# A change to a kernel

A Trainium2 kernel in raw Bass. Each change is traced through the code before it is run; then its result is given, and at the end why.

## The inputs

From the reference program:

~~~python
kernel_name = 'mk_seq_preln_d1_jaxref_r4_00af31'
~~~

The reference program's inputs, by name, type and shape:

~~~text
L0_attn_x: float32 [4, 2048, 256]
L0_attn_Wq: float32 [256, 256]
L0_attn_bq: float32 [256]
L0_attn_Wk: float32 [256, 256]
L0_attn_bk: float32 [256]
L0_attn_Wv: float32 [256, 256]
L0_attn_bv: float32 [256]
L0_attn_Wo: float32 [256, 256]
L0_attn_bo: float32 [256]
L0_ffn_W_r: float32 [256, 256]
L0_ffn_W_k: float32 [256, 256]
L0_ffn_W_v: float32 [256, 256]
L0_ffn_mu_r: float32 [256]
L0_ffn_mu_k: float32 [256]
~~~

## The kernel

This version passes the check below. Parts that the changes do not touch are left out, as marked.

~~~python
from contextlib import ExitStack
import concourse.bass as bass
from concourse import mybir
F32 = mybir.dt.float32
BF16 = mybir.dt.bfloat16
I32 = mybir.dt.int32
ALU = mybir.AluOpType
ACT = mybir.ActivationFunctionType
AX = mybir.AxisListType
P = 128
B, N, C, H = 4, 2048, 256, 16
D = C // H
KH = C // P
TB = 512
TT = TB // P
BLOCKS = B * N // TB
BPB = N // TB
G = 4
UNITS = B * H // G
QB = N // TB
ITS = UNITS * QB
CH = N // P
KB = N // TB
PARTS = 3
PAIRS = ((0, 0), (1, 0), (2, 0), (0, 1), (1, 1), (0, 2))
SR = len(PAIRS) * D
MR = SR + PARTS
QRING = 4
SCALE = float(D) ** 0.5
EPS = 1e-5
RSQRT_SEED = float(0x5F3759DF)
DMA = 16
class Steps:
    CREDIT = 2
    def __init__(self, sem, names):
        self.sem, self.names = sem, names
    def start(self, eng):
        eng.sem_inc(self.sem, self.CREDIT * len(self.names))
    def done(self, ins):
        ins.then_inc(self.sem, 1)
    def done_alone(self, eng):
        eng.sem_inc(self.sem, 1)
    def value(self, block, name):
        return (block + self.CREDIT) * len(self.names) + self.names.index(name) + 1
    def wait(self, eng, block, name):
        eng.wait_ge(self.sem, self.value(block, name))
LN_STEPS = ([f"stats{t}" for t in range(TT)] + ["all stats"] + [f"meanvar{t}" for t in range(TT)] +
            ["eps", "shift", "seed"] + [f"newton{n}{s}" for n in range(3) for s in "abc"] +
            [f"norm{t}" for t in range(TT)])
def settle(eng, sem):
    eng.sem_inc(sem, 1)
# ... lines 52 to 65 left out
    last = "seed"
# ... lines 67 to 70 left out
        steps.done(dve.scalar_tensor_tensor(out=z, in0=t, scalar=-0.5, in1=ve, op0=ALU.mult, op1=ALU.mult))
        steps.wait(dve, blk, f"newton{n}b")
        steps.done(dve.scalar_tensor_tensor(out=y, in0=z, scalar=1.5, in1=y, op0=ALU.add, op1=ALU.mult))
        last = f"newton{n}c"
# ... lines 75 to 83 left out
def stage_project(nc, psum, x, wqT, wkT, wvT, bq, bk, q_d, k_d, v_d):
    with ExitStack() as ctx:
        def sb(name, shape, dt):
            return ctx.enter_context(nc.sbuf_tensor(name, shape, dt))
        def sem(name):
            return ctx.enter_context(nc.semaphore(name))
        ident = sb("p_ident", [P, P], F32)
# ... lines 91 to 114 left out
        PER_SLOT = 4 + 4
        x_v = x.rearrange("b (m t p) c -> (b m) p t c", p=P, t=TT)
        block = ctx.enter_context(nc.Block())
# ... lines 118 to 153 left out
        def _(pool):
            make_identity(pool, ident, s_id)
        @block.vector
        def _(dve):
            ln.start(dve)
            spl.start(dve)
            def norm(blk, s, turn):
                dve.wait_ge(s_x[s], DMA * (turn + 1))
                layernorm(dve, ln, blk, x_sb[s], xn[s], stats, mv, work)
            def pair(turn, last):
                for s in range(2):
                    blk = turn * 2 + s
                    if not (last and s):
                        norm(blk + 1, 1 - s, turn + s)
                    for j, (n, h) in enumerate(jobs):
                        av.wait(dve, blk, f"part0_{n}{h}")
                        spl.done(dve.tensor_tensor(rest[s][:, j, :], full[s][:, j, :],
                                                   parts[s][:, j, 0, :], ALU.subtract))
                        spl.wait(dve, blk, f"rest_{n}{h}")
                        spl.done(dve.tensor_copy(parts[s][:, j, 1, :], rest[s][:, j, :]))
                        spl.wait(dve, blk, f"part1_{n}{h}")
                        spl.done(dve.tensor_tensor(parts[s][:, j, 2, :], rest[s][:, j, :],
                                                   parts[s][:, j, 1, :], ALU.subtract))
            norm(0, 0, 0)
            with dve.Fori(0, BLOCKS // 2 - 1) as turn:
                pair(turn, False)
            pair(BLOCKS // 2 - 1, True)
# ... lines 181 to 186 left out
            def turned(blk, s):
                ln.wait(te, blk, f"norm{TT - 1}")
                for h in range(KH):
                    for t in range(TT):
                        m = te.transpose(psum[:, h, t * P:(t + 1) * P], xn[s][:, t, h * P:(h + 1) * P],
                                         ident[:, :])
                    pt.done(m)
# ... lines 194 to 221 left out
            def keep_turned(blk, s):
                for h in range(KH):
                    pt.wait(ac, blk, f"turned{h}")
                    act.done(ac.copy(xnT[s][:, h, :], psum[:, h, :]))
# ... lines 226 to 245 left out
def stage_attend(nc, psum, q_d, k_d, v_d, num_d, den_d):
    LEAD = CH + 4
    AHEAD = LEAD - CH
    ST, O, SP, TR = 0, 4, 5, 7
    with ExitStack() as ctx:
        def sb(name, shape, dt):
            return ctx.enter_context(nc.sbuf_tensor(name, shape, dt))
        def sem(name):
            return ctx.enter_context(nc.semaphore(name))
        ks = sb("a_ks", [MR, 2, G, N], BF16)
        qs = sb("a_qs", [MR, QRING, G * TB], BF16)
# ... lines 257 to 260 left out
        ident = sb("a_ident", [P, P], BF16)
        mx = sb("a_mx", [P, G * TT, KB], F32)
        m = sb("a_m", [P, G * TT], F32)
        m_rest = sb("a_mrest", [P, G * TT], F32)
        m_parts = sb("a_mparts", [P, PARTS, G * TT], BF16)
        m_rows = sb("a_mrows", [PARTS * G * TT, P], BF16)
# ... lines 267 to 274 left out
        s_sp = sem("a_s_sp")
        s_mx = sem("a_s_mx")
        s_ch = sem("a_s_ch")
        s_mt = sem("a_s_mt")
        s_mc = sem("a_s_mc")
        s_mr = sem("a_s_mr")
        s_pv = sem("a_s_pv")
        s_oe = sem("a_s_oe")
        s_out = sem("a_s_out")
        s_te, s_sp_gate = sem("a_s_te"), sem("a_s_gate")
        K_INC, Q_INC, V_INC = DMA * len(PAIRS), DMA * len(PAIRS), DMA
        M_INC, OUT_INC = DMA * PARTS, DMA * 2 * G
        CHAIN = 5
        block = ctx.enter_context(nc.Block())
        @block.sync
        def _(sp):
            def load_k(piece):
                dst = ks[:, (piece // G) % 2, piece % G, :]
                for r, (_, a) in enumerate(PAIRS):
                    sp.dma_start(dst[r * D:(r + 1) * D, :],
                                 k_d[piece // H, (piece // (H // KH)) % KH, a,
                                     bass.ds((piece % (H // KH)) * D, D), :]).then_inc(s_k, DMA)
# ... lines 297 to 305 left out
                sp.dma_start(v_in[:, (piece // G) % 2, bass.ds(c, CH // G), :],
                             v_d[piece // G, :, bass.ds(c, CH // G), :]).then_inc(s_v, DMA)
            def rows(it):
                sp.wait_ge(s_mc, it + 1)
                settle(sp, s_sp_gate)
                for a in range(PARTS):
                    sp.dma_start(qs[SR + a:SR + a + 1, it % QRING, :].rearrange("o (n p) -> o n p", p=P),
                                 m_rows[a * G * TT:(a + 1) * G * TT, :]).then_inc(s_mr, DMA)
# ... lines 314 to 321 left out
            def body(it, k, q):
                sp.wait_ge(s_st, it * 2 * CH + 1)
                sp.wait_ge(s_vc, it * CH + CH)
                settle(sp, s_sp_gate)
                if k:
                    load_k(it + G)
                    load_v(it + G)
                else:
                    sp.sem_inc(s_k, K_INC)
                    sp.sem_inc(s_v, V_INC)
                if q:
                    load_q(it + QRING - 1)
                else:
                    sp.sem_inc(s_q, Q_INC)
                if not isinstance(it, int) or it + 1 < ITS:
                    rows(it + 1)
                sp.wait_ge(s_k, K_INC * (it + G + 1))
                settle(sp, s_sp_gate)
                sp.wait_ge(s_v, V_INC * (it + G + 1))
                settle(sp, s_sp_gate)
                sp.wait_ge(s_q, Q_INC * (it + QRING))
                settle(sp, s_sp_gate)
                out(it)
            sp.sem_inc(s_out, DMA)
            for n in range(G):
                load_k(n)
                if n < QRING - 1:
                    load_q(n)
# ... lines 350 to 359 left out
        def _(pool):
            make_identity(pool, ident, s_id)
            pool.wait_ge(s_id, 2)
            pool.memset(v_st[:, :, :, :], 0.0).then_inc(s_one, 1)
            pool.wait_ge(s_one, 1)
            pool.memset(v_st[:, :, :, D:D + 1], 1.0).then_inc(s_one, 1)
            for u in range(2):
                pool.wait_ge(s_one, 2 + u)
                pool.memset(ks[SR:MR, u, :, :], 1.0).then_inc(s_one, 1)
            pool.wait_ge(s_one, 4)
            def copy_v(it, c):
                pool.tensor_copy(v_st[:, c, :, 0:D],
                                 v_in[:, (it // QB) % 2, c, :].rearrange("p (g d) -> p g d", g=G)
                                 ).then_inc(s_vc, 1)
            pool.wait_ge(s_v, V_INC * G)
            for c in range(CH):
                copy_v(0, c)
            with pool.Fori(0, ITS - 1) as it:
                for c in range(CH):
                    if c in (0, CH - CH // G):
                        pool.wait_ge(s_v, V_INC * (it + G + (c > 0)))
                    pool.wait_ge(s_pv, it * CH + c + 3)
                    copy_v(it + 1, c)
        @block.scalar
        def _(ac):
            ac.sem_inc(s_exp, 2)
            ac.sem_inc(s_oe, 1)
            with ac.Fori(0, ITS) as it:
                for c in range(CH):
                    ac.wait_ge(s_pv, it * CH + c + 1)
                    for half in range(2):
                        ac.wait_ge(s_st, it * 2 * CH + 2 * c + half + 1)
                        ac.activation(p_sb[:, c % 2, 2 * half:2 * half + 2, :],
                                      psum[:, ST + 2 * half:ST + 2 * half + 2, :], ACT.Exp,
                                      scale=SCALE).then_inc(s_exp, 1)
                ac.wait_ge(s_pv, it * CH + CH + 2)
                ac.wait_ge(s_out, it * OUT_INC + DMA)
                ac.copy(o_sb[:, :], psum[:, O, :]).then_inc(s_oe, 1)
        def stream(it, c):
            late = c >= CH - AHEAD
            return it + 1 + late, (c + AHEAD) % CH, (LEAD + CH * it + c) * KB
        @block.vector
        def _(dve):
            def reduce(pair, tile):
                for kb in range(KB):
                    dve.wait_ge(s_sp, tile + kb + 1)
                    dve.tensor_reduce(mx[:, pair, kb:kb + 1], psum[:, SP + kb % 2, :], AX.X, ALU.max
                                      ).then_inc(s_mx, 1)
            def chain(blk, tiles):
                dve.wait_ge(s_mx, tiles)
                dve.tensor_reduce(m[:, :], mx[:, :, :], AX.X, ALU.max).then_inc(s_ch, 1)
                dve.wait_ge(s_ch, blk * CHAIN + 1)
                dve.wait_ge(s_mt, blk) if not isinstance(blk, int) or blk else None
                dve.tensor_scalar(m_parts[:, 0, :], m[:, :], -1.0, None, ALU.mult).then_inc(s_ch, 1)
                dve.wait_ge(s_ch, blk * CHAIN + 2)
                dve.scalar_tensor_tensor(out=m_rest[:, :], in0=m[:, :], scalar=-1.0, in1=m_parts[:, 0, :],
                                         op0=ALU.mult, op1=ALU.subtract).then_inc(s_ch, 1)
                dve.wait_ge(s_ch, blk * CHAIN + 3)
                dve.tensor_copy(m_parts[:, 1, :], m_rest[:, :]).then_inc(s_ch, 1)
                dve.wait_ge(s_ch, blk * CHAIN + 4)
                dve.tensor_tensor(m_parts[:, 2, :], m_rest[:, :], m_parts[:, 1, :], ALU.subtract
                                  ).then_inc(s_ch, 1)
            def keep_rows(blk):
                dve.wait_ge(s_mt, blk + 1)
                dve.wait_ge(s_mr, M_INC * blk) if not isinstance(blk, int) or blk else None
                dve.tensor_copy(m_rows[:, :], psum[0:PARTS * G * TT, TR, 0:P // 2].bitcast(BF16)
                                ).then_inc(s_mc, 1)
            def body(it, steps):
                for c in steps:
                    blk, pair, tile = stream(it, c)
                    reduce(pair, tile)
                    if pair == CH - 1:
                        chain(blk, tile + KB)
                    if pair == 1 and c:
                        keep_rows(it + 1)
            for pair in range(CH):
                reduce(pair, pair * KB)
            chain(0, CH * KB)
            keep_rows(0)
            for pair in range(AHEAD):
                reduce(pair, (CH + pair) * KB)
            with dve.Fori(0, ITS - 2) as it:
                body(it, range(CH))
            body(ITS - 2, range(CH - AHEAD))
            keep_rows(ITS - 1)
        @block.tensor
        def _(te):
            def scores(it, c, half):
                te.wait_ge(s_exp, it * 2 * CH + 2 * c + half + 1)
                for g in range(2 * half, 2 * half + 2):
                    mm = te.matmul(psum[:, ST + g, :], ks[0:MR, (it // QB) % 2, g, c * P:(c + 1) * P],
                                   qs[0:MR, it % QRING, g * TB:(g + 1) * TB], start=True, stop=True)
                mm.then_inc(s_st, 1)
            def peak(blk, pair, tile, kbs):
                for kb in kbs:
                    te.wait_ge(s_mx, tile + kb - 1) if not isinstance(tile, int) or tile + kb > 1 else None
                    te.matmul(psum[:, SP + kb % 2, :], qs[0:SR, blk % QRING, pair * P:(pair + 1) * P],
                              ks[0:SR, (blk // QB) % 2, pair // TT, kb * TB:(kb + 1) * TB],
                              start=True, stop=True).then_inc(s_sp, 1)
            def turn(blk):
                te.wait_ge(s_ch, CHAIN * (blk + 1))
                te.wait_ge(s_mc, blk) if not isinstance(blk, int) or blk else None
                settle(te, s_te)
                te.transpose(psum[0:PARTS * G * TT, TR, 0:P // 2].bitcast(BF16),
                             m_parts[:, :, :].rearrange("p a n -> p (a n)"), ident[:, :]).then_inc(s_mt, 1)
            def times_v(it, c):
                te.wait_ge(s_exp, it * 2 * CH + 2 * c + 4)
                te.wait_ge(s_vc, it * CH + c + 1)
                if c == 0:
                    te.wait_ge(s_oe, it + 1)
                for g in range(G):
                    mm = te.matmul(psum[32 * g:32 * g + 32, O, :], v_st[:, c, g, :],
                                   p_sb[:, c % 2, g, :], start=(c == 0), stop=(c == CH - 1))
                mm.then_inc(s_pv, 1)
            def body(it, steps):
                te.wait_ge(s_mr, M_INC * (it + 1))
                for c in range(CH):
                    blk, pair, tile = stream(it, c)
                    ahead = c < steps
                    if ahead and c == 0:
                        te.wait_ge(s_k, K_INC * (it + G))
                    if ahead and pair == 3 * TT:
                        te.wait_ge(s_k, K_INC * (it + G + 1))
                    if ahead and pair == 0:
                        te.wait_ge(s_q, Q_INC * (it + 3))
                    scores(it, c, 0)
                    if ahead:
                        peak(blk, pair, tile, (0,))
                    scores(it, c, 1)
                    if ahead:
                        peak(blk, pair, tile, (1,))
                    if c:
                        times_v(it, c - 1)
                    if ahead:
                        peak(blk, pair, tile, (2, 3))
                    if steps and c == CH - AHEAD:
                        turn(it + 1)
                times_v(it, CH - 1)
            te.sem_inc(s_pv, 2)
            te.wait_ge(s_id, 2)
            te.wait_ge(s_q, Q_INC)
            for n in range(G):
                te.wait_ge(s_k, K_INC * (n + 1))
                for pair in range(TT * n, TT * n + TT):
                    peak(0, pair, pair * KB, range(KB))
            te.wait_ge(s_one, 4)
            te.wait_ge(s_q, Q_INC * (QRING - 1))
            turn(0)
            for pair in range(AHEAD):
                peak(1, pair, (CH + pair) * KB, range(KB))
            with te.Fori(0, ITS - 2) as it:
                body(it, CH)
            body(ITS - 2, CH - AHEAD)
            body(ITS - 1, 0)
def stage_invert(nc, den_d, rden_d):
    W = H * B * N // P
    with ExitStack() as ctx:
        d = ctx.enter_context(nc.sbuf_tensor("i_den", [P, W], F32))
        r = ctx.enter_context(nc.sbuf_tensor("i_rden", [P, W], F32))
        s_in, s_r, s_o = (ctx.enter_context(nc.semaphore(f"i_s_{n}")) for n in ("in", "r", "out"))
        block = ctx.enter_context(nc.Block())
        @block.sync
        def _(sp):
            sp.dma_start(d[:, :], den_d.rearrange("h (a w) -> (h a) w", w=W)).then_inc(s_in, DMA)
            sp.wait_ge(s_r, 1)
            sp.dma_start(rden_d.rearrange("h (a w) -> (h a) w", w=W), r[:, :]).then_inc(s_o, DMA)
            sp.wait_ge(s_o, DMA)
        @block.vector
        def _(dve):
            dve.wait_ge(s_in, DMA)
            dve.reciprocal(r[:, :], d[:, :]).then_inc(s_r, 1)
def stage_mix(nc, psum, x, num_d, rden_d, bv, woT, bo, wrT, wkT, wvT, mu_r, mu_k, out):
    with ExitStack() as ctx:
        def sb(name, shape, dt):
            return ctx.enter_context(nc.sbuf_tensor(name, shape, dt))
        def sem(name):
            return ctx.enter_context(nc.semaphore(name))
        def two(name, shape):
            return [sb(f"m_{name}{s}", shape, F32) for s in range(2)]
        ident = sb("m_ident", [P, P], F32)
        w_sb = {n: sb(f"m_w{n}", [P, KH, C], F32) for n in "orkv"}
        col = {n: sb(f"m_{n}", [P, KH], F32) for n in ("bv", "mr", "mk")}
        bo_sb = sb("m_bo", [P, C], F32)
        x_sb, x1 = two("x", [P, TT, C]), two("x1", [P, TT, C])
        num, rden, hT = two("num", [P, KH, TB]), two("rden", [P, KH, TB]), two("hT", [P, KH, TB])
        xn = sb("m_xn", [P, TT, C], F32)
        xT = two("xT", [P, KH, TB + 1])
        diff = sb("m_diff", [P, KH, TB], F32)
        xr, xk = two("xr", [P, KH, TB]), two("xk", [P, KH, TB])
        kr, ka = sb("m_kr", [P, KH, TB], F32), sb("m_ka", [P, KH, TB], F32)
        gate = two("gate", [P, TT, C])
        y = two("y", [P, TT, C])
        stats = sb("m_stats", [P, TT, 6], F32)
        mv = sb("m_mv", [P, TT, 2], F32)
        work = sb("m_work", [P, 5, TT], F32)
        s_w, s_id, s_gate = sem("m_s_w"), sem("m_s_id"), sem("m_s_gate")
        s_in = [sem(f"m_s_in{s}") for s in range(2)]
        s_out = [sem(f"m_s_out{s}") for s in range(2)]
        HH = H // KH
        N_IN = (HH + 2) * KH
        ln = Steps(sem("m_s_ln"), ["x1"] + LN_STEPS)
        pf = Steps(sem("m_s_pf"), ["proj", "turned0", "turned1"])
        pb_ = Steps(sem("m_s_pb"), ["k", "r", "v"])
        gf = Steps(sem("m_s_gf"), ["h0", "h1", "xb"])
        gb = Steps(sem("m_s_gb"), ["sq", "y"])
        af = Steps(sem("m_s_af"), ["bias0", "bias1", "xT0", "xT1"])
        ab = Steps(sem("m_s_ab"), ["relu", "gate"])
        vb = Steps(sem("m_s_vb"), ["prev", "diff", "xk0", "xk1", "xr0", "xr1"])
        vy = Steps(sem("m_s_vy"), ["gated"])
        NW = 4 + 3 + 1
        x_v = x.rearrange("b (m t p) c -> (b m) p t c", p=P, t=TT)
        out_v = out.rearrange("b (m t p) c -> (b m) p t c", p=P, t=TT)
        block = ctx.enter_context(nc.Block())
        def turns(eng, front, back):
            def one(first, last):
                for n in range(BPB):
                    if not (last and n == BPB - 1):
                        front(first + n + 1, n + 1)
                    back(first + n, n)
            front(0, 0)
            with eng.Fori(0, B - 1) as seq:
                one(seq * BPB, False)
            one((B - 1) * BPB, True)
        def uses(blk):
            return blk // 2
        @block.sync
        def _(sp):
            for n, src in (("o", woT), ("r", wrT), ("k", wkT), ("v", wvT)):
                sp.dma_start(w_sb[n][:, :, :], src.rearrange("(k p) n -> p k n", p=P)).then_inc(s_w, DMA)
            for n, src in (("bv", bv), ("mr", mu_r), ("mk", mu_k)):
                sp.dma_start(col[n][:, :], src).then_inc(s_w, DMA)
            sp.dma_start(bo_sb[:, :], bo.rearrange("(o c) -> o c", o=1).to_broadcast([P, C])
                         ).then_inc(s_w, DMA)
            def front(blk, n):
                s = n % 2
                gf.wait(sp, blk - 2, "xb")
                ln.wait(sp, blk - 2, "x1")
                settle(sp, s_gate)
                tok = bass.ds(blk * TB, TB)
                for k in range(KH):
                    sp.dma_start(num[s][:, k, :], num_d[k * P:(k + 1) * P, tok]).then_inc(s_in[s], DMA)
                    for h in range(HH):
                        sp.dma_start(rden[s][h * D:(h + 1) * D, k, :],
                                     rden_d[k * HH + h:k * HH + h + 1, tok].to_broadcast([D, TB])
                                     ).then_inc(s_in[s], DMA)
                    sp.dma_start(x_sb[s][:, 2 * k:2 * k + 2, :], x_v[blk, :, 2 * k:2 * k + 2, :]
                                 ).then_inc(s_in[s], DMA)
            def back(blk, n):
                gb.wait(sp, blk, "y")
                settle(sp, s_gate)
                sp.dma_start(out_v[blk, :, :, :], y[n % 2][:, :, :]).then_inc(s_out[n % 2], DMA)
            for s in range(2):
                sp.sem_inc(s_out[s], DMA)
            def ahead(blk, n):
                if not (isinstance(blk, int) and blk + 2 >= BLOCKS):
                    front(blk + 2, n)
                back(blk, n)
            front(0, 0)
            front(1, 1)
            with sp.Fori(0, B - 1) as seq:
                for n in range(BPB):
                    ahead(seq * BPB + n, n)
            for n in range(BPB):
                ahead((B - 1) * BPB + n, n)
            for s in range(2):
                sp.wait_ge(s_out[s], DMA * (BLOCKS // 2 + 1))
        @block.gpsimd
        def _(pool):
            gf.start(pool)
            gb.start(pool)
            make_identity(pool, ident, s_id)
            pool.wait_ge(s_w, DMA * NW)
            def front(blk, n):
                s = n % 2
                pool.wait_ge(s_in[s], DMA * N_IN * (uses(blk) + 1))
                for k in range(KH):
                    pf.wait(pool, blk - 2, "proj")
                    gf.done(pool.tensor_tensor(hT[s][:, k, :], num[s][:, k, :], rden[s][:, k, :], ALU.mult))
                gf.done(pool.tensor_tensor(x_sb[s][:, :, :], x_sb[s][:, :, :],
                                           bo_sb[:, :].unsqueeze(1).to_broadcast([P, TT, C]), ALU.add))
            def back(blk, n):
                s = n % 2
                ab.wait(pool, blk, "relu")
                pb_.wait(pool, blk - 1, "v")
                gb.done(pool.tensor_tensor(ka[:, :, :], kr[:, :, :], kr[:, :, :], ALU.mult))
                vy.wait(pool, blk, "gated")
                gb.done(pool.tensor_tensor(y[s][:, :, :], y[s][:, :, :], x1[s][:, :, :], ALU.add))
            turns(pool, front, back)
        @block.scalar
        def _(ac):
            af.start(ac)
            ab.start(ac)
            ac.wait_ge(s_w, DMA * NW)
            def front(blk, n):
                s = n % 2
                for k in range(KH):
                    gf.wait(ac, blk, f"h{k}")
                    af.done(ac.activation(hT[s][:, k, :], hT[s][:, k, :], ACT.Identity,
                                          bias=col["bv"][:, k:k + 1]))
                for k in range(KH):
                    pf.wait(ac, blk, f"turned{k}")
                    vb.wait(ac, blk - 1, "prev")
                    af.done(ac.copy(xT[s][:, k, 1:TB + 1], psum[:, 2 + k, :]))
            def back(blk, n):
                s = n % 2
                pb_.wait(ac, blk, "k")
                gb.wait(ac, blk - 1, "sq")
                ab.done(ac.activation(kr[:, :, :], psum[:, 4:6, :], ACT.Relu))
                pb_.wait(ac, blk, "r")
                vy.wait(ac, blk - 2, "gated")
                ab.done(ac.activation(gate[s][:, :, :].rearrange("p t c -> p (t c)"),
                                      psum[:, 6:8, :].rearrange("p a c -> p (a c)"), ACT.Sigmoid))
            turns(ac, front, back)
        @block.vector
        def _(dve):
            for steps in (ln, vb, vy):
                steps.start(dve)
            dve.wait_ge(s_w, DMA * NW)
            def front(blk, n):
                s = n % 2
                pf.wait(dve, blk, "proj")
                gf.wait(dve, blk, "xb")
                gb.wait(dve, blk - 2, "y")
                ln.done(dve.tensor_tensor(x1[s][:, :, :].rearrange("p t c -> p (t c)"),
                                          psum[:, 0:2, :].rearrange("p a c -> p (a c)"),
                                          x_sb[s][:, :, :].rearrange("p t c -> p (t c)"), ALU.add))
                ln.wait(dve, blk, "x1")
                pf.wait(dve, blk - 1, "turned1")
                layernorm(dve, ln, blk, x1[s], xn, stats, mv, work)
                af.wait(dve, blk, "xT1")
                if n % BPB == 0:
                    vb.done(dve.memset(xT[s][:, :, 0:1], 0.0))
                else:
                    vb.done(dve.tensor_copy(xT[s][:, :, 0:1], xT[1 - s][:, :, TB:TB + 1]))
                vb.wait(dve, blk, "prev")
                vb.done(dve.tensor_tensor(diff[:, :, :], xT[s][:, :, 1:TB + 1], xT[s][:, :, 0:TB],
                                          ALU.subtract))
                vb.wait(dve, blk, "diff")
                pb_.wait(dve, blk - 2, "r")
                for name, dst, mu in (("xk", xk, "mk"), ("xr", xr, "mr")):
                    for k in range(KH):
                        vb.done(dve.scalar_tensor_tensor(out=dst[s][:, k, :], in0=diff[:, k, :],
                                                         scalar=col[mu][:, k:k + 1], in1=xT[s][:, k, 0:TB],
                                                         op0=ALU.mult, op1=ALU.add))
            def back(blk, n):
                s = n % 2
                pb_.wait(dve, blk, "v")
                ab.wait(dve, blk, "gate")
                dve.wait_ge(s_out[s], DMA * (uses(blk) + 1))
                vy.done(dve.tensor_tensor(y[s][:, :, :].rearrange("p t c -> p (t c)"),
                                          psum[:, 4:6, :].rearrange("p a c -> p (a c)"),
                                          gate[s][:, :, :].rearrange("p t c -> p (t c)"), ALU.mult))
            turns(dve, front, back)
        @block.tensor
        def _(te):
            pf.start(te)
            pb_.start(te)
            te.wait_ge(s_w, DMA * NW)
            te.wait_ge(s_id, 2)
            def by_token(bank, lhsT, w, steps):
                for t in range(TT):
                    for k in range(KH):
                        mm = te.matmul(psum[:, bank + t // 2, (t % 2) * C:(t % 2 + 1) * C],
                                       lhsT[:, k, t * P:(t + 1) * P], w[:, k, :],
                                       start=(k == 0), stop=(k == KH - 1))
                steps.done(mm)
            def proj(blk, n):
                af.wait(te, blk, "bias1")
                ln.wait(te, blk - 1, "x1")
                by_token(0, hT[n % 2], w_sb["o"], pf)
            def turned(blk, n):
                ln.wait(te, blk, f"norm{TT - 1}")
                af.wait(te, blk - 1, "xT1")
                for h in range(KH):
                    for t in range(TT):
                        mm = te.transpose(psum[:, 2 + h, t * P:(t + 1) * P], xn[:, t, h * P:(h + 1) * P],
                                          ident[:, :])
                    pf.done(mm)
            def products(blk, n):
                s = n % 2
                vb.wait(te, blk, "xk1")
                vy.wait(te, blk - 1, "gated")
                for h in range(KH):
                    for k in range(KH):
                        mm = te.matmul(psum[:, 4 + h, :], w_sb["k"][:, k, h * P:(h + 1) * P], xk[s][:, k, :],
                                       start=(k == 0), stop=(k == KH - 1))
                pb_.done(mm)
                vb.wait(te, blk, "xr1")
                ab.wait(te, blk - 1, "gate")
                by_token(6, xr[s], w_sb["r"], pb_)
            def value(blk, n):
                gb.wait(te, blk, "sq")
                by_token(4, ka, w_sb["v"], pb_)
            pending = []
            def front(blk, n):
                proj(blk, n)
                if isinstance(blk, int) and blk == 0:
                    turned(blk, n)
                else:
                    pending.append((blk, n))
            def back(blk, n):
                products(blk, n)
                if pending:
                    turned(*pending.pop())
                value(blk, n)
            turns(te, front, back)
def build(nc, a):
    dram = nc.dram_tensor
    q_d = dram("q_parts", (BLOCKS, KH, PARTS, P, TB), BF16).ap()
    k_d = dram("k_parts", (B, KH, PARTS, P, N), BF16).ap()
    v_d = dram("v_rows", (UNITS, P, CH, G * D), F32).ap()
    num_d = dram("numerators", (C, B * N), F32).ap()
    den_d = dram("denominators", (H, B * N), F32).ap()
    rden_d = dram("inverse_denominators", (H, B * N), F32).ap()
    with nc.psum_tensor("psum", [P, 8, TB], F32) as psum:
        stage_project(nc, psum, a["x"], a["wqT"], a["wkT"], a["wvT"], a["bq"], a["bk"], q_d, k_d, v_d)
        stage_attend(nc, psum, q_d, k_d, v_d, num_d, den_d)
        stage_invert(nc, den_d, rden_d)
        stage_mix(nc, psum, a["x"], num_d, rden_d, a["bv"], a["woT"], a["bo"], a["fwrT"], a["fwkT"],
                  a["fwvT"], a["mu_r"], a["mu_k"], a["out"])
def kernel(L0_attn_x, L0_attn_Wq, L0_attn_bq, L0_attn_Wk, L0_attn_bk, L0_attn_Wv, L0_attn_bv,
           L0_attn_Wo, L0_attn_bo, L0_ffn_W_r, L0_ffn_W_k, L0_ffn_W_v, L0_ffn_mu_r, L0_ffn_mu_k):
# ... lines 782 to 784 left out
    turned = {"wqT": L0_attn_Wq, "wkT": L0_attn_Wk, "wvT": L0_attn_Wv, "woT": L0_attn_Wo,
              "fwrT": L0_ffn_W_r, "fwkT": L0_ffn_W_k, "fwvT": L0_ffn_W_v}
# ... lines 787 to 789 left out
    arrays.update(x=np.asarray(L0_attn_x), bo=np.asarray(L0_attn_bo))
    nc = bacc.Bacc("TRN2", target_bir_lowering=False, num_devices=1)
    a = {n: nc.dram_tensor(n, w.shape, mybir.dt.from_np(w.dtype), kind="ExternalInput").ap()
         for n, w in arrays.items()}
    a["out"] = nc.dram_tensor("out", (B, N, C), F32, kind="ExternalOutput").ap()
# ... lines 795 to 797 left out
~~~

## The check

Each version is built for the chip and then run in the instruction-level simulator with its race detector on. The run must end, and the outputs must be finite and agree with the reference within bounds. A version can fail by a data race, a semaphore race, a deadlock, NaN or inf, wrong values, a read of memory that it has not written, or a refusal by the build. The simulator fills memory that was never written with NaN and refuses most reads of bytes that still belong to an earlier tile. The race detector takes semaphore waits and drains, with what follows from them, as order. Queue order serves between TensorE's matmuls and transposes, except in the row-tile case below; on another engine it does not order a compute instruction's write after an earlier compute instruction's read, whatever the distance. It also counts as data races, when nothing orders them, two engines on one PSUM bank and 32-partition quadrant, reads included; two matmuls from different row tiles of one tiling mode into one bank and quadrant; and two Pool instructions in which different Q7 cores both read or both write the same 16 partitions, the cores being counted from each operand's start partition. A wait on an engine's compute instruction covers its earlier compute instructions. Most reads of SBUF or PSUM bytes last written under another tensor's name are refused, padding included.

## Change 1, to the kernel above

~~~diff
--- before.py
+++ after.py
@@ -246,7 +246,10 @@
 def stage_attend(nc, psum, q_d, k_d, v_d, num_d, den_d):
     LEAD = CH + 4
     AHEAD = LEAD - CH
-    ST, O, SP, TR = 0, 4, 5, 7
+    ST, O, RING = 0, 4, 5
+    NRING, TURN_AT = 3, CH - AHEAD + 1
+    SLOTS = CH * KB + 2
+    FIRST = LEAD * KB + 2
     with ExitStack() as ctx:
         def sb(name, shape, dt):
             return ctx.enter_context(nc.sbuf_tensor(name, shape, dt))
@@ -275,8 +278,6 @@
         s_sp = sem("a_s_sp")
         s_mx = sem("a_s_mx")
         s_ch = sem("a_s_ch")
-        s_mt = sem("a_s_mt")
-        s_mc = sem("a_s_mc")
         s_mr = sem("a_s_mr")
         s_pv = sem("a_s_pv")
         s_oe = sem("a_s_oe")
@@ -285,6 +286,14 @@
         K_INC, Q_INC, V_INC = DMA * len(PAIRS), DMA * len(PAIRS), DMA
         M_INC, OUT_INC = DMA * PARTS, DMA * 2 * G
         CHAIN = 5
+        def stream(it, c):
+            late = c >= CH - AHEAD
+            return it + 1 + late, (c + AHEAD) % CH, c * KB + 2 * (c > TURN_AT)
+        def slot(it, n):
+            return FIRST + SLOTS * it + n, RING + (FIRST + n) % NRING
+        TURN = (TURN_AT + 1) * KB
+        SKIPPED = TURN - (CH - AHEAD) * KB
+        BEFORE = range(-AHEAD, CH)
         block = ctx.enter_context(nc.Block())
         @block.sync
         def _(sp):
@@ -306,7 +315,7 @@
                 sp.dma_start(v_in[:, (piece // G) % 2, bass.ds(c, CH // G), :],
                              v_d[piece // G, :, bass.ds(c, CH // G), :]).then_inc(s_v, DMA)
             def rows(it):
-                sp.wait_ge(s_mc, it + 1)
+                sp.wait_ge(s_mx, NRING + slot(it - 1, TURN)[0] + 2)
                 settle(sp, s_sp_gate)
                 for a in range(PARTS):
                     sp.dma_start(qs[SR + a:SR + a + 1, it % QRING, :].rearrange("o (n p) -> o n p", p=P),
@@ -343,6 +352,7 @@
                 settle(sp, s_sp_gate)
                 out(it)
             sp.sem_inc(s_out, DMA)
+            sp.sem_inc(s_mr, DMA)
             for n in range(G):
                 load_k(n)
                 if n < QRING - 1:
@@ -395,21 +405,18 @@
                 ac.wait_ge(s_pv, it * CH + CH + 2)
                 ac.wait_ge(s_out, it * OUT_INC + DMA)
                 ac.copy(o_sb[:, :], psum[:, O, :]).then_inc(s_oe, 1)
-        def stream(it, c):
-            late = c >= CH - AHEAD
-            return it + 1 + late, (c + AHEAD) % CH, (LEAD + CH * it + c) * KB
         @block.vector
         def _(dve):
-            def reduce(pair, tile):
+            def reduce(it, pair, first):
                 for kb in range(KB):
-                    dve.wait_ge(s_sp, tile + kb + 1)
-                    dve.tensor_reduce(mx[:, pair, kb:kb + 1], psum[:, SP + kb % 2, :], AX.X, ALU.max
+                    n, bank = slot(it, first + kb)
+                    dve.wait_ge(s_sp, n + 1)
+                    dve.tensor_reduce(mx[:, pair, kb:kb + 1], psum[:, bank, :], AX.X, ALU.max
                                       ).then_inc(s_mx, 1)
-            def chain(blk, tiles):
-                dve.wait_ge(s_mx, tiles)
+            def chain(it, blk, first):
+                dve.wait_ge(s_mx, NRING + slot(it, first + KB)[0])
                 dve.tensor_reduce(m[:, :], mx[:, :, :], AX.X, ALU.max).then_inc(s_ch, 1)
                 dve.wait_ge(s_ch, blk * CHAIN + 1)
-                dve.wait_ge(s_mt, blk) if not isinstance(blk, int) or blk else None
                 dve.tensor_scalar(m_parts[:, 0, :], m[:, :], -1.0, None, ALU.mult).then_inc(s_ch, 1)
                 dve.wait_ge(s_ch, blk * CHAIN + 2)
                 dve.scalar_tensor_tensor(out=m_rest[:, :], in0=m[:, :], scalar=-1.0, in1=m_parts[:, 0, :],
@@ -419,29 +426,27 @@
                 dve.wait_ge(s_ch, blk * CHAIN + 4)
                 dve.tensor_tensor(m_parts[:, 2, :], m_rest[:, :], m_parts[:, 1, :], ALU.subtract
                                   ).then_inc(s_ch, 1)
-            def keep_rows(blk):
-                dve.wait_ge(s_mt, blk + 1)
-                dve.wait_ge(s_mr, M_INC * blk) if not isinstance(blk, int) or blk else None
-                dve.tensor_copy(m_rows[:, :], psum[0:PARTS * G * TT, TR, 0:P // 2].bitcast(BF16)
-                                ).then_inc(s_mc, 1)
+            def keep_rows(it):
+                n, bank = slot(it, TURN)
+                dve.wait_ge(s_sp, n + 2)
+                dve.wait_ge(s_mr, M_INC * (it + 1) + DMA)
+                dve.tensor_copy(m_rows[:, :], psum[0:PARTS * G * TT, bank, 0:P // 2].bitcast(BF16)
+                                ).then_inc(s_mx, 2)
             def body(it, steps):
                 for c in steps:
-                    blk, pair, tile = stream(it, c)
-                    reduce(pair, tile)
+                    blk, pair, first = stream(it, c)
+                    reduce(it, pair, first)
                     if pair == CH - 1:
-                        chain(blk, tile + KB)
-                    if pair == 1 and c:
-                        keep_rows(it + 1)
-            for pair in range(CH):
-                reduce(pair, pair * KB)
-            chain(0, CH * KB)
-            keep_rows(0)
-            for pair in range(AHEAD):
-                reduce(pair, (CH + pair) * KB)
+                        chain(it, blk, first)
+                    if c == TURN_AT:
+                        keep_rows(it)
+            body(-1, BEFORE)
             with dve.Fori(0, ITS - 2) as it:
                 body(it, range(CH))
             body(ITS - 2, range(CH - AHEAD))
-            keep_rows(ITS - 1)
+            dve.wait_ge(s_sp, slot(ITS - 2, TURN)[0])
+            dve.sem_inc(s_mx, SKIPPED)
+            keep_rows(ITS - 2)
         @block.tensor
         def _(te):
             def scores(it, c, half):
@@ -450,18 +455,21 @@
                     mm = te.matmul(psum[:, ST + g, :], ks[0:MR, (it // QB) % 2, g, c * P:(c + 1) * P],
                                    qs[0:MR, it % QRING, g * TB:(g + 1) * TB], start=True, stop=True)
                 mm.then_inc(s_st, 1)
-            def peak(blk, pair, tile, kbs):
+            def peak(it, c, kbs):
+                blk, pair, first = stream(it, c)
                 for kb in kbs:
-                    te.wait_ge(s_mx, tile + kb - 1) if not isinstance(tile, int) or tile + kb > 1 else None
-                    te.matmul(psum[:, SP + kb % 2, :], qs[0:SR, blk % QRING, pair * P:(pair + 1) * P],
+                    n, bank = slot(it, first + kb)
+                    te.wait_ge(s_mx, n + 1)
+                    te.matmul(psum[:, bank, :], qs[0:SR, blk % QRING, pair * P:(pair + 1) * P],
                               ks[0:SR, (blk // QB) % 2, pair // TT, kb * TB:(kb + 1) * TB],
                               start=True, stop=True).then_inc(s_sp, 1)
-            def turn(blk):
-                te.wait_ge(s_ch, CHAIN * (blk + 1))
-                te.wait_ge(s_mc, blk) if not isinstance(blk, int) or blk else None
+            def turn(it):
+                n, bank = slot(it, TURN)
+                te.wait_ge(s_ch, CHAIN * (it + 2))
+                te.wait_ge(s_mx, n + 1)
                 settle(te, s_te)
-                te.transpose(psum[0:PARTS * G * TT, TR, 0:P // 2].bitcast(BF16),
-                             m_parts[:, :, :].rearrange("p a n -> p (a n)"), ident[:, :]).then_inc(s_mt, 1)
+                te.transpose(psum[0:PARTS * G * TT, bank, 0:P // 2].bitcast(BF16),
+                             m_parts[:, :, :].rearrange("p a n -> p (a n)"), ident[:, :]).then_inc(s_sp, 2)
             def times_v(it, c):
                 te.wait_ge(s_exp, it * 2 * CH + 2 * c + 4)
                 te.wait_ge(s_vc, it * CH + c + 1)
@@ -472,9 +480,9 @@
                                    p_sb[:, c % 2, g, :], start=(c == 0), stop=(c == CH - 1))
                 mm.then_inc(s_pv, 1)
             def body(it, steps):
-                te.wait_ge(s_mr, M_INC * (it + 1))
+                te.wait_ge(s_mr, M_INC * (it + 1) + DMA)
                 for c in range(CH):
-                    blk, pair, tile = stream(it, c)
+                    blk, pair, _ = stream(it, c)
                     ahead = c < steps
                     if ahead and c == 0:
                         te.wait_ge(s_k, K_INC * (it + G))
@@ -484,51 +492,39 @@
                         te.wait_ge(s_q, Q_INC * (it + 3))
                     scores(it, c, 0)
                     if ahead:
-                        peak(blk, pair, tile, (0,))
+                        peak(it, c, (0,))
                     scores(it, c, 1)
                     if ahead:
-                        peak(blk, pair, tile, (1,))
+                        peak(it, c, (1,))
                     if c:
                         times_v(it, c - 1)
                     if ahead:
-                        peak(blk, pair, tile, (2, 3))
-                    if steps and c == CH - AHEAD:
-                        turn(it + 1)
+                        peak(it, c, (2, 3))
+                    if c == steps and steps:
+                        te.wait_ge(s_mx, NRING + slot(it, TURN)[0] - SKIPPED)
+                        te.sem_inc(s_sp, SKIPPED)
+                    if c == TURN_AT and steps:
+                        turn(it)
                 times_v(it, CH - 1)
             te.sem_inc(s_pv, 2)
+            te.sem_inc(s_mx, NRING)
             te.wait_ge(s_id, 2)
             te.wait_ge(s_q, Q_INC)
             for n in range(G):
                 te.wait_ge(s_k, K_INC * (n + 1))
                 for pair in range(TT * n, TT * n + TT):
-                    peak(0, pair, pair * KB, range(KB))
+                    peak(-1, pair - AHEAD, range(KB))
             te.wait_ge(s_one, 4)
             te.wait_ge(s_q, Q_INC * (QRING - 1))
-            turn(0)
-            for pair in range(AHEAD):
-                peak(1, pair, (CH + pair) * KB, range(KB))
+            for c in range(CH - AHEAD, CH):
+                peak(-1, c, range(KB))
+                if c == TURN_AT:
+                    turn(-1)
             with te.Fori(0, ITS - 2) as it:
                 body(it, CH)
             body(ITS - 2, CH - AHEAD)
             body(ITS - 1, 0)
-def stage_invert(nc, den_d, rden_d):
-    W = H * B * N // P
-    with ExitStack() as ctx:
-        d = ctx.enter_context(nc.sbuf_tensor("i_den", [P, W], F32))
-        r = ctx.enter_context(nc.sbuf_tensor("i_rden", [P, W], F32))
-        s_in, s_r, s_o = (ctx.enter_context(nc.semaphore(f"i_s_{n}")) for n in ("in", "r", "out"))
-        block = ctx.enter_context(nc.Block())
-        @block.sync
-        def _(sp):
-            sp.dma_start(d[:, :], den_d.rearrange("h (a w) -> (h a) w", w=W)).then_inc(s_in, DMA)
-            sp.wait_ge(s_r, 1)
-            sp.dma_start(rden_d.rearrange("h (a w) -> (h a) w", w=W), r[:, :]).then_inc(s_o, DMA)
-            sp.wait_ge(s_o, DMA)
-        @block.vector
-        def _(dve):
-            dve.wait_ge(s_in, DMA)
-            dve.reciprocal(r[:, :], d[:, :]).then_inc(s_r, 1)
-def stage_mix(nc, psum, x, num_d, rden_d, bv, woT, bo, wrT, wkT, wvT, mu_r, mu_k, out):
+def stage_mix(nc, psum, x, num_d, den_d, rden_d, bv, woT, bo, wrT, wkT, wvT, mu_r, mu_k, out):
     with ExitStack() as ctx:
         def sb(name, shape, dt):
             return ctx.enter_context(nc.sbuf_tensor(name, shape, dt))
@@ -549,20 +545,25 @@
         kr, ka = sb("m_kr", [P, KH, TB], F32), sb("m_ka", [P, KH, TB], F32)
         gate = two("gate", [P, TT, C])
         y = two("y", [P, TT, C])
+        W = H * B * N // P
+        den, inv = sb("m_den", [P, W], F32), sb("m_inv", [P, W], F32)
         stats = sb("m_stats", [P, TT, 6], F32)
         mv = sb("m_mv", [P, TT, 2], F32)
         work = sb("m_work", [P, 5, TT], F32)
         s_w, s_id, s_gate = sem("m_s_w"), sem("m_s_id"), sem("m_s_gate")
+        s_den, s_inv, s_rden = sem("m_s_den"), sem("m_s_inv"), sem("m_s_rden")
         s_in = [sem(f"m_s_in{s}") for s in range(2)]
         s_out = [sem(f"m_s_out{s}") for s in range(2)]
         HH = H // KH
         N_IN = (HH + 2) * KH
         ln = Steps(sem("m_s_ln"), ["x1"] + LN_STEPS)
-        pf = Steps(sem("m_s_pf"), ["proj", "turned0", "turned1"])
+        pf = Steps(sem("m_s_pf"), ["proj"])
+        pf_t = Steps(sem("m_s_pt"), ["turned0", "turned1"])
         pb_ = Steps(sem("m_s_pb"), ["k", "r", "v"])
         gf = Steps(sem("m_s_gf"), ["h0", "h1", "xb"])
         gb = Steps(sem("m_s_gb"), ["sq", "y"])
-        af = Steps(sem("m_s_af"), ["bias0", "bias1", "xT0", "xT1"])
+        af = Steps(sem("m_s_af"), ["bias0", "bias1"])
+        at = Steps(sem("m_s_at"), ["xT0", "xT1"])
         ab = Steps(sem("m_s_ab"), ["relu", "gate"])
         vb = Steps(sem("m_s_vb"), ["prev", "diff", "xk0", "xk1", "xr0", "xr1"])
         vy = Steps(sem("m_s_vy"), ["gated"])
@@ -570,20 +571,20 @@
         x_v = x.rearrange("b (m t p) c -> (b m) p t c", p=P, t=TT)
         out_v = out.rearrange("b (m t p) c -> (b m) p t c", p=P, t=TT)
         block = ctx.enter_context(nc.Block())
-        def turns(eng, front, back):
-            def one(first, last):
+        def turns(eng, turn):
+            with eng.Fori(0, B - 1) as seq:
                 for n in range(BPB):
-                    if not (last and n == BPB - 1):
-                        front(first + n + 1, n + 1)
-                    back(first + n, n)
-            front(0, 0)
-            with eng.Fori(0, B - 1) as seq:
-                one(seq * BPB, False)
-            one((B - 1) * BPB, True)
+                    turn(seq * BPB + n, n)
+            for n in range(BPB):
+                turn((B - 1) * BPB + n, n)
+        def there(blk):
+            return not isinstance(blk, int) or blk < BLOCKS
         def uses(blk):
             return blk // 2
         @block.sync
         def _(sp):
+            flat = "h (a w) -> (h a) w"
+            sp.dma_start(den[:, :], den_d.rearrange(flat, w=W)).then_inc(s_den, DMA)
             for n, src in (("o", woT), ("r", wrT), ("k", wkT), ("v", wvT)):
                 sp.dma_start(w_sb[n][:, :, :], src.rearrange("(k p) n -> p k n", p=P)).then_inc(s_w, DMA)
             for n, src in (("bv", bv), ("mr", mu_r), ("mk", mu_k)):
@@ -610,17 +611,16 @@
                 sp.dma_start(out_v[blk, :, :, :], y[n % 2][:, :, :]).then_inc(s_out[n % 2], DMA)
             for s in range(2):
                 sp.sem_inc(s_out[s], DMA)
-            def ahead(blk, n):
-                if not (isinstance(blk, int) and blk + 2 >= BLOCKS):
-                    front(blk + 2, n)
+            def turn(blk, n):
+                if there(blk + 3):
+                    front(blk + 3, n + 3)
                 back(blk, n)
-            front(0, 0)
-            front(1, 1)
-            with sp.Fori(0, B - 1) as seq:
-                for n in range(BPB):
-                    ahead(seq * BPB + n, n)
-            for n in range(BPB):
-                ahead((B - 1) * BPB + n, n)
+            sp.wait_ge(s_inv, 1)
+            sp.dma_start(rden_d.rearrange(flat, w=W), inv[:, :]).then_inc(s_rden, DMA)
+            sp.wait_ge(s_rden, DMA)
+            for n in range(3):
+                front(n, n)
+            turns(sp, turn)
             for s in range(2):
                 sp.wait_ge(s_out[s], DMA * (BLOCKS // 2 + 1))
         @block.gpsimd
@@ -637,30 +637,34 @@
                     gf.done(pool.tensor_tensor(hT[s][:, k, :], num[s][:, k, :], rden[s][:, k, :], ALU.mult))
                 gf.done(pool.tensor_tensor(x_sb[s][:, :, :], x_sb[s][:, :, :],
                                            bo_sb[:, :].unsqueeze(1).to_broadcast([P, TT, C]), ALU.add))
-            def back(blk, n):
+            def turn(blk, n):
                 s = n % 2
                 ab.wait(pool, blk, "relu")
                 pb_.wait(pool, blk - 1, "v")
                 gb.done(pool.tensor_tensor(ka[:, :, :], kr[:, :, :], kr[:, :, :], ALU.mult))
+                if there(blk + 2):
+                    front(blk + 2, n + 2)
                 vy.wait(pool, blk, "gated")
                 gb.done(pool.tensor_tensor(y[s][:, :, :], y[s][:, :, :], x1[s][:, :, :], ALU.add))
-            turns(pool, front, back)
+            for n in range(2):
+                front(n, n)
+            turns(pool, turn)
         @block.scalar
         def _(ac):
-            af.start(ac)
-            ab.start(ac)
+            for steps in (af, at, ab):
+                steps.start(ac)
             ac.wait_ge(s_w, DMA * NW)
-            def front(blk, n):
-                s = n % 2
+            def add_bias(blk, n):
                 for k in range(KH):
                     gf.wait(ac, blk, f"h{k}")
-                    af.done(ac.activation(hT[s][:, k, :], hT[s][:, k, :], ACT.Identity,
+                    af.done(ac.activation(hT[n % 2][:, k, :], hT[n % 2][:, k, :], ACT.Identity,
                                           bias=col["bv"][:, k:k + 1]))
+            def keep_turned(blk, n):
                 for k in range(KH):
-                    pf.wait(ac, blk, f"turned{k}")
+                    pf_t.wait(ac, blk, f"turned{k}")
                     vb.wait(ac, blk - 1, "prev")
-                    af.done(ac.copy(xT[s][:, k, 1:TB + 1], psum[:, 2 + k, :]))
-            def back(blk, n):
+                    at.done(ac.copy(xT[n % 2][:, k, 1:TB + 1], psum[:, 2 + k, :]))
+            def turn(blk, n):
                 s = n % 2
                 pb_.wait(ac, blk, "k")
                 gb.wait(ac, blk - 1, "sq")
@@ -669,11 +673,20 @@
                 vy.wait(ac, blk - 2, "gated")
                 ab.done(ac.activation(gate[s][:, :, :].rearrange("p t c -> p (t c)"),
                                       psum[:, 6:8, :].rearrange("p a c -> p (a c)"), ACT.Sigmoid))
-            turns(ac, front, back)
+                if there(blk + 1):
+                    keep_turned(blk + 1, n + 1)
+                if there(blk + 2):
+                    add_bias(blk + 2, n + 2)
+            add_bias(0, 0)
+            keep_turned(0, 0)
+            add_bias(1, 1)
+            turns(ac, turn)
         @block.vector
         def _(dve):
             for steps in (ln, vb, vy):
                 steps.start(dve)
+            dve.wait_ge(s_den, DMA)
+            dve.reciprocal(inv[:, :], den[:, :]).then_inc(s_inv, 1)
             dve.wait_ge(s_w, DMA * NW)
             def front(blk, n):
                 s = n % 2
@@ -684,9 +697,9 @@
                                           psum[:, 0:2, :].rearrange("p a c -> p (a c)"),
                                           x_sb[s][:, :, :].rearrange("p t c -> p (t c)"), ALU.add))
                 ln.wait(dve, blk, "x1")
-                pf.wait(dve, blk - 1, "turned1")
+                pf_t.wait(dve, blk - 1, "turned1")
                 layernorm(dve, ln, blk, x1[s], xn, stats, mv, work)
-                af.wait(dve, blk, "xT1")
+                at.wait(dve, blk, "xT1")
                 if n % BPB == 0:
                     vb.done(dve.memset(xT[s][:, :, 0:1], 0.0))
                 else:
@@ -709,11 +722,16 @@
                 vy.done(dve.tensor_tensor(y[s][:, :, :].rearrange("p t c -> p (t c)"),
                                           psum[:, 4:6, :].rearrange("p a c -> p (a c)"),
                                           gate[s][:, :, :].rearrange("p t c -> p (t c)"), ALU.mult))
-            turns(dve, front, back)
+            def turn(blk, n):
+                if there(blk + 1):
+                    front(blk + 1, n + 1)
+                back(blk, n)
+            front(0, 0)
+            turns(dve, turn)
         @block.tensor
         def _(te):
-            pf.start(te)
-            pb_.start(te)
+            for steps in (pf, pf_t, pb_):
+                steps.start(te)
             te.wait_ge(s_w, DMA * NW)
             te.wait_ge(s_id, 2)
             def by_token(bank, lhsT, w, steps):
@@ -729,12 +747,12 @@
                 by_token(0, hT[n % 2], w_sb["o"], pf)
             def turned(blk, n):
                 ln.wait(te, blk, f"norm{TT - 1}")
-                af.wait(te, blk - 1, "xT1")
+                at.wait(te, blk - 1, "xT1")
                 for h in range(KH):
                     for t in range(TT):
                         mm = te.transpose(psum[:, 2 + h, t * P:(t + 1) * P], xn[:, t, h * P:(h + 1) * P],
                                           ident[:, :])
-                    pf.done(mm)
+                    pf_t.done(mm)
             def products(blk, n):
                 s = n % 2
                 vb.wait(te, blk, "xk1")
@@ -750,19 +768,16 @@
             def value(blk, n):
                 gb.wait(te, blk, "sq")
                 by_token(4, ka, w_sb["v"], pb_)
-            pending = []
-            def front(blk, n):
-                proj(blk, n)
-                if isinstance(blk, int) and blk == 0:
-                    turned(blk, n)
-                else:
-                    pending.append((blk, n))
-            def back(blk, n):
+            def turn(blk, n):
+                if there(blk + 1):
+                    proj(blk + 1, n + 1)
                 products(blk, n)
-                if pending:
-                    turned(*pending.pop())
+                if there(blk + 1):
+                    turned(blk + 1, n + 1)
                 value(blk, n)
-            turns(te, front, back)
+            proj(0, 0)
+            turned(0, 0)
+            turns(te, turn)
 def build(nc, a):
     dram = nc.dram_tensor
     q_d = dram("q_parts", (BLOCKS, KH, PARTS, P, TB), BF16).ap()
@@ -774,8 +789,7 @@
     with nc.psum_tensor("psum", [P, 8, TB], F32) as psum:
         stage_project(nc, psum, a["x"], a["wqT"], a["wkT"], a["wvT"], a["bq"], a["bk"], q_d, k_d, v_d)
         stage_attend(nc, psum, q_d, k_d, v_d, num_d, den_d)
-        stage_invert(nc, den_d, rden_d)
-        stage_mix(nc, psum, a["x"], num_d, rden_d, a["bv"], a["woT"], a["bo"], a["fwrT"], a["fwkT"],
+        stage_mix(nc, psum, a["x"], num_d, den_d, rden_d, a["bv"], a["woT"], a["bo"], a["fwrT"], a["fwkT"],
                   a["fwvT"], a["mu_r"], a["mu_k"], a["out"])
 def kernel(L0_attn_x, L0_attn_Wq, L0_attn_bq, L0_attn_Wk, L0_attn_bk, L0_attn_Wv, L0_attn_bv,
            L0_attn_Wo, L0_attn_bo, L0_ffn_W_r, L0_ffn_W_k, L0_ffn_W_v, L0_ffn_mu_r, L0_ffn_mu_k):
~~~

### Trace

1. Hunks in order.
- Attend constants: banks 5, 6, 7 become one ring; AHEAD=4, TURN_AT=13, SLOTS=66, FIRST=82, TURN=56, SKIPPED=56−48=8.
- `s_mt` and `s_mc` are removed; `slot` is new.
- SP: `rows` waits on `s_mx`; `s_mr` gets a credit of 16.
- DVE: `reduce`, `chain`, `keep_rows` use slots; the tail adds `sem_inc(s_mx, SKIPPED)`.
- TE: `peak` and `turn` use slots; credit `sem_inc(s_mx, NRING)`; tail `sem_inc(s_sp, SKIPPED)`; prologue reordered.
- `stage_invert` moves into `stage_mix` (`den`, `inv`, `s_den`, `s_inv`, `s_rden`).
- Mix: `pf` splits off `pf_t`, `af` splits off `at`; SP leads by 3 blocks, Pool and ACT bias by 2.

2. Slot numbering. n = 82 + 66·it + first. For it=−1, c=−4: 16−16 = 0. c=11 gives 60..63, c=13 gives 68..71, the turn 72 (with 73, since it increments by 2), c=14 gives 16+58=74, c=15 gives 78..81, and it=0, c=0 gives 82. 66 mod 3 = 0, so the bank is 5 + n mod 3 on every trip, and the bank expression stays static.

3. Ring reuse. `s_mx` = 3 + slots consumed. Peak n waits `s_mx >= n+1`: slot n−3, the same bank, is consumed. Turn slot 72 (bank 5) waits 73, so 69 is consumed. Slot 73 (bank 6) is never written. Slot 74 (bank 7) waits 75, so 71 is consumed. Slot 75 (bank 5) waits 76; `keep_rows` takes the count from 75 to 77, so the wait is met only by that copy. `reduce` waits n+1 on `s_sp`, `keep_rows` waits n+2 = 74, the transpose's jump from 72. Bank use is exclusive.

4. The TE credit on `s_mx`. It precedes every peak, and DVE's first increment needs `s_sp >= 1`, so it is ordered before them. `rows(0)` waits 3+72+2 = 77, reached only by `keep_rows(-1)`. The call `rows(0)` and its surrounding waits are left out.

5. Chain and `m_parts`. In `body(-1)`, c=11 gives late false, blk 0, pair 15; chain waits 3+64 = 67, its last reduce. `turn(-1)` waits `s_ch >= 5`; `turn(0)` waits 10 after chain blk 1. Does the removed `s_mt` wait leave the next `m_parts` write unordered after the transpose's read? `keep_rows(it-1)` waits `s_sp >= n+2` on the same DVE stream earlier, which covers it. Does the next write to `mx` follow chain's read of it? `dve.wait_ge(s_ch, blk * CHAIN + 1)` stands between them.

6. `s_mr`. Value = 16 + 48 per `rows`. `keep_rows(-1)` waits 16, the SP credit issued before any load. Can DMA increments meet that wait instead? `rows(0)` needs this very copy, so no. `keep_rows(0)` waits 64, and `rows(1)` needs `keep_rows(0)`. TE `body(0)` waits 64; `rows(1)` needs `turn(0)` inside that body. Each value has one way to be met.

7. TE prologue. `peak(-1, c)` for c=12 now runs before `turn(-1)` with blk 0+1 = 1, pair 0, after `s_q >= Q_INC*3`, with keys all loaded by `s_k >= K_INC*4`. DVE order: reduces to c=11, chain, c=12, c=13, keep. TE's turn waits `s_mx >= 73` and `s_ch >= 5`, both reachable. No cycle forms.

8. Tail, it=62, base 82+4092 = 4174. Peaks end at slot 4221, so `s_sp` = 4222 and `s_mx` = 4225 after the last reduce. TE at c=12 waits 3+4230−8 = 4225, then adds 8 to `s_sp`: 4230. DVE waits `s_sp >= 4230` after chain, then adds 8 to `s_mx`: 4233. `turn(62)` waits 4231, met only by that jump; bank 5+138 mod 3 = 5, with all reduces done. Transpose gives 4232 = n+2. `rows(63)` waits 4235, met by the copy. Is TE's sequencer increment racing with peak increments still in flight? Its wait on 4225 follows the reduce that followed the last peak, so none is outstanding. Is DVE's increment ahead of its own reduce increments? It waits on TE's increment, which follows 4225. Is DVE's wait at 4225 in chain, or TE's, meetable by the jump? The jump follows TE's wait, which the reduce alone meets; the same increment meets chain's wait.

9. Inversion. W = 16·8192/128 = 1024, 4 KiB each. `den` DMA → `s_den` 16 → reciprocal → `s_inv` → store → `sp.wait_ge(s_rden, DMA)` before `front(0, 0)`. `den_d` is read after the block boundary, as `num_d` is. Space per partition: weights 8 KiB; x, x1, num, rden, hT, xr, xk, gate, y 8 KiB each (72); xT about 8; xn, diff, kr, ka 16; den, inv 8; small ones 2. About 114 KiB, far below 208.

10. Split steps. `pf` has one name: value(blk) = blk+3, credit 2, so blocks −2 and −1 pass on credit. `at` "xT1" of −1 is 4, the credit; likewise `pf_t`. Each step's increments stay in block order on its engine.

11. Mix start. SP `front(0)`, `front(1)` pass on credits. `front(2)` waits gf(0,"xb") and ln(0,"x1"). Pool `front(0)` → ACT `add_bias(0)` → TE `proj(0)` → DVE x1(0): reachable without SP. Pool's `s_in[0]` wait 320·1: N_IN = 20; `front(2)`'s DMAs start only after xb(0), so the count is unambiguous.

12. Steady state, cycles. SP `turn(0)`: `front(3)` needs xb(1) (prologue) and x1(1), from DVE `turn(0)`, needing `proj(1)`, first in TE `turn(0)`, needing `add_bias(1)` in ACT's prologue. Pool `turn(b)`: sq(b), then `front(b+2)` needs loads from SP `turn(b-1)` and `proj(b)`. SP `front(b+2)` needs xb(b) from Pool `turn(b-2)` and x1(b) from DVE `turn(b-1)`, which needs y(b−2) only. SP reaches it after `back(b-2)`. DVE `front(b+1)` needs xT1(b+1): ACT relu(b), gate(b), then `keep_turned(b+1)`, after TE `products(b)`, `turned(b+1)`. ACT `add_bias(b+2)` needs Pool h(b+2), after sq(b), needing relu(b), v(b−1). `value(b)` needs sq(b) only. gated(b) waits `s_out` of b−2, stored in SP `turn(b-2)`, earlier than `front(b+2)`. Every chain points backwards.

13. Mix hazards. `hT[s]` rewrite for b+2 waits `pf(b,"proj")`, which follows bias(b). Pool's in-place `x_sb` add follows the load, which follows x1(b). `xT[s]` copy for b+1 waits prev(b), covering DVE's earlier reads of block b−1. Banks 2–3: `turned` waits `at` xT1 of the previous block. Banks 4–5: k(b) waits gated(b−1); `value` waits sq after relu. Banks 0–1: `proj` waits x1 of the previous block. `y` rewrite waits `s_out`. `xn` rewrite waits `pf_t` turned1.

14. Last trips. `there` drops blocks ≥16 only for integers; in the loop blk+3 ≤ 14. SP skips at 13..15, Pool at 14, 15. Parity n+3 matches blk+3 since BPB is even; `n % BPB` resets at n+1 = 4.

15. Weighing. No fault was followed to failure. The riskiest new accesses are the tail increments, closed by `te.wait_ge(s_mx, NRING + slot(it, TURN)[0] - SKIPPED)`, and bank 5 after the turn, closed by `te.wait_ge(s_mx, n + 1)`. A residual risk is a semaphore race on waits passed by a jump of 2 or 8. The version is expected to pass.

Verdict before the run: it passes the check (chance of passing: 80 in 100).

### Result

The version passed the check.

## Why change 1 passed

A near version failed with a semaphore race:

~~~text
SemaphoreRace: PE (I-4207) increments semaphore 121:a_s_sp from 4222 to 4230 and is not ordered after DVE (I-2546)'s wait for it >= 4220, which can be met by PE (I-4184) (incremented it to 4220) and also by this update: on hardware the wait may pass after either.
~~~

From that version to this one:

~~~diff
--- before.py
+++ after.py
@@ -445,4 +445,5 @@
                 body(it, range(CH))
             body(ITS - 2, range(CH - AHEAD))
+            dve.wait_ge(s_sp, slot(ITS - 2, TURN)[0])
             dve.sem_inc(s_mx, SKIPPED)
             keep_rows(ITS - 2)
@@ -501,4 +502,5 @@
                         peak(it, c, (2, 3))
                     if c == steps and steps:
+                        te.wait_ge(s_mx, NRING + slot(it, TURN)[0] - SKIPPED)
                         te.sem_inc(s_sp, SKIPPED)
                     if c == TURN_AT and steps:
~~~

The weakest place is the tail of the slot ring in `stage_attend`, where bare sequencer increments stand in for the eight skipped slots. At it = 62 the base is 82 + 66·62 = 4174, the last peaks take slots 4218 to 4221, and `s_sp` ends at 4222. The deciding rule behind the message: an increment that a wait does not count, but could also meet, must be ordered after that wait or after the increments that the wait counts.

In the near version `te.sem_inc(s_sp, SKIPPED)` took `s_sp` from 4222 to 4230 with nothing placing it after DVE's last three reduce waits, for 4220 to 4222, or after the peak increments that they count; the peak of slot 4221 waits for `s_mx >= 4222`, which covers only the reduces up to slot 4218. The wait for 4220 is `dve.wait_ge(s_sp, n + 1)` for slot 4219, so either that peak or the jump could release it. The Trainium skill page "PSUM — Partial Sum Buffer" agrees: a sequencer-only increment waits for dispatch, not completion.

`te.wait_ge(s_mx, NRING + slot(it, TURN)[0] - SKIPPED)` closes it. It waits for 3 + 4230 − 8 = 4225, reached by the reduce of slot 4221, which follows all those waits. `dve.wait_ge(s_sp, slot(ITS - 2, TURN)[0])` makes DVE's jump of `s_mx` from 4225 to 4233 follow TensorE's jump, and so its wait for 4225. That wait was safe from the jump even without the line, because `chain` waits for 4225 earlier on DVE, which orders the jump after the reduce increments that TensorE's wait counts. A version lacking only that line was not run. The simulator pass settles nothing about the chip.

The trace in hindsight. Step 8 decided it: it computed 4222, 4225, 4230 and 4233 and placed TensorE's jump after the last reduce, which also orders it after the wait that the near version's message names. It asked there only about peak increments still in flight, and did not list DVE's waits on `s_sp`; for DVE's jump of `s_mx` it did check the waits for 4225. Step 15 named the same closing line. Step 12's "which needs y(b−2) only" is too narrow: x1(b) also waits for proj(b) and xb(b), through `pf.wait(dve, blk, "proj")` and `gf.wait(dve, blk, "xb")`; both come from earlier turns or from the start of the same one, so its conclusion stands. Step 4 flagged that `rows(0)` and its waits are left out; step 6 still rests on that call. Step 9 rested on the block boundary ordering the read of `den_d`, and step 13 on the left-out `layernorm` for `xn`. The result settles, for the simulator, step 15's doubt about waits passed by jumps of 2 or 8.

To carry over. When a change pads a counting semaphore with a bare `sem_inc` for skipped slots, list every wait at or below the old value, which does not count the `sem_inc`, and check that a wait or an explicit drain placed before the `sem_inc` orders it after each of them, or after the increments that each of them counts, on both engines of the ring.
